# A change to a kernel

A Trainium2 kernel in Tile for eight cores. Each change is traced through the code before it is run; then its result is given, and at the end why.

## The inputs

From the reference program:

~~~python
kernel_name = 'mk_hybrid_d1_jaxref_r8_39ab5f'
~~~

The reference program's inputs, by name, type and shape, before any split over the cores:

~~~text
L0_attn_a_content: bfloat16 [4, 1024, 128]
L0_attn_a_Wq: bfloat16 [128, 128]
L0_attn_a_Wk: bfloat16 [128, 128]
L0_attn_a_Wv: bfloat16 [128, 128]
L0_attn_b_w_qkv: bfloat16 [384, 128]
L0_attn_b_w_out: bfloat16 [128, 128]
L0_attn_b_b_out: bfloat16 [128]
L0_ffn_router_w: bfloat16 [128, 8]
L0_ffn_expert_bias: bfloat16 [8]
L0_ffn_w1: bfloat16 [8, 128, 128]
L0_ffn_w2: bfloat16 [8, 128, 128]
L0_ffn_w3: bfloat16 [8, 128, 128]
L0_ffn_sw1: bfloat16 [128, 128]
L0_ffn_sw2: bfloat16 [128, 128]
L0_ffn_sw3: bfloat16 [128, 128]
~~~

## The kernel

This version passes the check below. Lines that stand in the diff are not repeated here, as marked.

~~~python
import math
import numpy as np
import concourse.bass as bass
import concourse.tile as tile
from concourse import mybir
F32 = mybir.dt.float32
BF16 = mybir.dt.bfloat16
I32 = mybir.dt.int32
U32 = mybir.dt.uint32
ALU = mybir.AluOpType
AF = mybir.ActivationFunctionType
AX = mybir.AxisListType
P = 128
H = 16
HD = 8
NE = 8
EPS = 1e-5
SCALE = HD ** -0.5
GROUPS = [list(range(8))]
def input_shard_spec():
    return {}
def _rope_table():
    inv = (1.0 / 10000.0 ** (np.arange(0, HD, 2, dtype=np.float32) / np.float32(HD))).astype(np.float32)
    t = np.arange(1024, dtype=np.float32)
    fr = t[:, None] * inv[None, :]
    c = np.cos(fr).T.astype(np.float32)
    s = np.sin(fr).T.astype(np.float32)
    cc = np.tile(np.concatenate([c, c], axis=0), (H, 1))
    ss = np.tile(np.concatenate([s, s], axis=0), (H, 1))
    return np.ascontiguousarray(np.stack([cc, ss], axis=1).reshape(P, 2, 2, 512).astype(np.float32))
def kernel(tc, ins, outs):
    nc = tc.nc
    out = outs[0]
    x_in = ins["L0_attn_a_content"].rearrange("b (h n) d -> b h n d", h=2)
    rtab = nc.inline_tensor(_rope_table())
    htab = nc.inline_tensor(np.repeat((np.arange(8) % 2).astype(np.float32), P).reshape(8, P, 1))
# ... lines 37 to 42 stand in the diff
        wk = st.enter_context(tc.sbuf_pool(name="wk", bufs=2))
        pp = st.enter_context(tc.sbuf_pool(name="pp", bufs=8))
        psS = st.enter_context(tc.psum_pool(name="psS", bufs=2))
        psY = st.enter_context(tc.psum_pool(name="psY", bufs=1))
        psH = st.enter_context(tc.psum_pool(name="psH", bufs=3))
        def mps(shape, dt=F32):
            return psH.tile(shape, dt, name="hps", tag="hps")
        def hps(shape, dt=F32):
            return psH.tile(shape, dt, name="hps", tag="hps")
        st.enter_context(tc.manual_schedule())
        ones = cp.tile([P, P], BF16, name="ones")
        ident = cp.tile([P, P], BF16, name="ident")
        identf = cp.tile([P, P], F32, name="identf")
        hmask = cp.tile([P, H, P], BF16, name="hmask")
        iota_e = cp.tile([P, NE], F32, name="iota_e")
        nc.gpsimd.memset(ones[:], 1.0)
        nc.gpsimd.affine_select(out=ident[:], in_=ones[:], pattern=[[-1, P]], compare_op=ALU.is_equal, fill=0.0, base=0, channel_multiplier=1)
        hone = cp.tile([P, H, 1], BF16, name="hone")
        nc.gpsimd.affine_select(out=hone[:], in_=ones[:, 0:H].rearrange("p (h o) -> p h o", o=1), pattern=[[-HD, H], [0, 1]], compare_op=ALU.is_ge, fill=0.0, base=0, channel_multiplier=1)
        nc.gpsimd.affine_select(out=hmask[:], in_=hone[:].broadcast_to([P, H, P]), pattern=[[HD, H], [0, P]], compare_op=ALU.is_ge, fill=0.0, base=HD - 1, channel_multiplier=-1)
        nc.gpsimd.iota(iota_e[:], pattern=[[1, NE]], base=0, channel_multiplier=0, allow_small_or_imprecise_dtypes=True)
        xn = cp.tile([P, 8, P], BF16, name="xn")
        wa = cp.tile([P, 3, P], BF16, name="wa")
        for j, n in ((1, "Wk"), (0, "Wq"), (2, "Wv")):
            nc.scalar.dma_start(out=wa[:, j, :], in_=ins["L0_attn_a_" + n][:, :])
        for b in (0, 2):
            nc.sync.dma_start(out=xn[:, b:b + 2, :], in_=x_in[bass.ds(batch, 1), bass.ds(half, 1), b * P:(b + 2) * P, :].rearrange("o q (b p) d -> p (o q b) d", p=P))
        nc.sync.dma_start(out=xn[:, 4:8, :], in_=x_in[bass.ds(batch, 1), bass.ds(1 - half, 1), :, :].rearrange("o q (b p) d -> p (o q b) d", p=P))
        flag = cp.tile([P, 1], F32, name="flag")
        nc.sync.dma_start(out=flag[:], in_=htab[bass.ds(pid, 1), :, :].rearrange("o p f -> (o p) f"))
        wq_raw = cp.tile([P, 4, P], BF16, name="wq_raw")
        nc.sync.dma_start(out=wq_raw[:, 0:3, :], in_=ins["L0_attn_b_w_qkv"].rearrange("(b e) d -> e b d", e=P))
        nc.sync.dma_start(out=wq_raw[:, 3, :], in_=ins["L0_attn_b_w_out"][:, :])
        rw = cp.tile([P, NE], BF16, name="rw")
        nc.sync.dma_start(out=rw[:], in_=ins["L0_ffn_router_w"][:, :])
        rwf = cp.tile([P, NE], F32, name="rwf")
        ebias = cp.tile([P, NE], F32, name="ebias")
        nc.gpsimd.dma_start(out=ebias[:], in_=ins["L0_ffn_expert_bias"].rearrange("(o e) -> o e", o=1).broadcast_to([P, NE]))
        bout = cp.tile([P, P], F32, name="bout")
        nc.gpsimd.dma_start(out=bout[:], in_=ins["L0_attn_b_b_out"].rearrange("(o e) -> o e", o=1).broadcast_to([P, P]))
        w1 = cp.tile([P, 9, P], BF16, name="w1")
        w3 = cp.tile([P, 9, P], BF16, name="w3")
        w2 = cp.tile([P, 9, P], BF16, name="w2")
        for t, r, sh in ((w1, "L0_ffn_w1", "L0_ffn_sw1"), (w3, "L0_ffn_w3", "L0_ffn_sw3"), (w2, "L0_ffn_w2", "L0_ffn_sw2")):
            nc.sync.dma_start(out=t[:, 8, :], in_=ins[sh][:, :])
            nc.sync.dma_start(out=t[:, 0:8, :], in_=ins[r].rearrange("e d h -> d e h"))
        rope = cp.tile([P, 2, 2, 512], F32, name="rope")
        nc.sync.dma_start(out=rope[:, :, 0, :], in_=rtab[:, :, bass.ds(half, 1), :].rearrange("p a o t -> p a (o t)"))
        nc.sync.dma_start(out=rope[:, :, 1, :], in_=rtab[:, :, bass.ds(1 - half, 1), :].rearrange("p a o t -> p a (o t)"))
        def rsqrt(mv, n):
# ... lines 93 to 121 stand in the diff
            v = cp.tile([P, n, H, HD + 1], BF16, name=name)
            nc.gpsimd.memset(v[:, :, :, HD:HD + 1], 1.0)
            return v
        def normalized(x, mv, r, n):
            res = []
            for b in range(n):
                xl = wk.tile([P, P], BF16, name="xl", tag="xl", bufs=6)
                normalize(xl[:], x[:, b, :], mv, r, b)
                res.append(xl)
            return res
        def transposed(dst, xls, eng):
            pt = mps([P, len(xls), P], BF16)
            for b, xl in enumerate(xls):
                nc.tensor.transpose(out=pt[:, b, :], in_=xl[:], identity=ident[:])
            copy(eng, dst, pt[:].rearrange("p b t -> p (b t)"))
        def copy(eng, o, i):
# ... lines 138 to 170 stand in the diff
            def mm(self, o, l, r):
                if self.t is None:
                    self.t = psY.tile([P, self.n, H, HD + 1], F32, name="y", tag="y")
                b, h, d = o
                nc.tensor.matmul(out=self.t[:, b, h, d], lhsT=l, rhs=r, start=self.first, stop=False, skip_group_check=True)
                self.first = False
        def attention(yb, y0, qm, n, keys, g0=None, opens=False, done=None, before=None):
            nq = n * P
            U = 1024 // nq
            every_d, ones_d, v_d = slice(0, HD + 1), slice(HD, HD + 1), slice(0, HD)
            def values(pt, pd, V, kblk, h0):
                for u in range(U):
                    h = h0 + u
                    for qb in range(n):
                        l = pt[:, u, qb * P:(qb + 1) * P]
                        if g0 is None or kblk is None or kblk < g0 + qb:
                            yb.mm((y0 + qb, h, every_d), l, V[:, h, :])
                        else:
                            yb.mm((y0 + qb, h, ones_d), l, V[:, h, HD:HD + 1])
                            if kblk == g0 + qb:
                                yb.mm((y0 + qb, h, v_d), pd[:, u, :], V[:, h, 0:HD])
            tiles = [(k, h0) for k in keys for h0 in range(0, H, U)]
# ... lines 193 to 220 stand in the diff
            nq = n * P
            mv, r = ln_stats(x, n)
# ... lines 223 to 237 stand in the diff
            g = wk.tile([P, n, NE], BF16, name="g", tag="g")
            mx = wk.tile([P, n], F32, name="mx", tag="mx")
            ex = wk.tile([P, n, NE], F32, name="ex", tag="ex")
            sm = wk.tile([P, n], F32, name="sm", tag="sm")
            sel = wk.tile([P, n, NE], F32, name="sel", tag="sel")
            t8 = wk.tile([P, n, 8], F32, name="t8", tag="t8")
# ... lines 244 to 269 stand in the diff
            h1, h3, tha = {}, {}, {}
            def up(w, es):
                t = hps([P, EG, nq])
                for k, e in enumerate(es):
                    nc.tensor.matmul(out=t[:, k, :], lhsT=w[:, e, :], rhs=xTh[:], start=True, stop=True, skip_group_check=True)
                return t
            def up1(i):
                if i == len(groups) - 1:
                    t = hps([P, 2, nq])
                    for j, w in ((0, w1), (1, w3)):
                        nc.tensor.matmul(out=t[:, j, :], lhsT=w[:, 8, :], rhs=xTh[:], start=True, stop=True, skip_group_check=True)
                    h1[i], h3[i] = t[:, 0:1, :], t[:, 1:2, :]
                else:
                    h1[i] = up(w1, groups[i])[:]
# ... lines 284 to 357 stand in the diff
        qma = [cp.tile([P, H, n * P], BF16, name=f"qma{c}") for c, (b0, n) in enumerate(CHK)]
        wT = cp.tile([P, 4, P], BF16, name="wT")
        wrot = cp.tile([P, 2, P], BF16, name="wrot")
        mv0 = cp.tile([P, 2, 2], F32, name="mv0")
        mv1 = cp.tile([P, 6, 2], F32, name="mv1")
        for b in range(2):
            bn(xn[:, b, :], mv0, b)
        r0 = rsqrt(mv0, 2)
        transposed(xaT[0][:], normalized(xn[:, 0:2, :], mv0, r0, 2), "act")
        def project(c):
            pk = hps([P, 2, 2 * P])
            nc.tensor.matmul(out=pk[:, 0, :], lhsT=wa[:, 1, :], rhs=xaT[c][:], start=True, stop=True, skip_group_check=True)
            if c < 2:
                nc.tensor.matmul(out=pk[:, 1, :], lhsT=wa[:, 0, :], rhs=xaT[c][:], start=True, stop=True, skip_group_check=True)
            return pk
        def values_a(c):
            pv = hps([P, 2, P])
            for b2 in range(2):
                nc.tensor.matmul(out=pv[:, b2, :], lhsT=xaT[c][:, b2 * P:(b2 + 1) * P], rhs=wa[:, 2, :], start=True, stop=True, skip_group_check=True)
# ... lines 377 to 390 stand in the diff
                q_masks(qma[0], qsb0, 2, 4 * i, 4)
        def opening():
            values_a(0)
            for b in range(2, 6):
# ... lines 395 to 431 stand in the diff
        qmb = [cp.tile([P, H, n * P], BF16, name=f"qmb{c}") for c, (b0, n) in enumerate(CHK)]
        every = [cp.tile([P, 8, n * P], BF16, name=f"every{c}") for c, (b0, n) in enumerate(CHK)]
        own_done, all_done = [False] * 3, [False] * 3
        def rotated(dst, xT, j, o, b0, n):
            nq = n * P
            pos = b0 * P
            pk = hps([P, 2, nq])
            nc.tensor.matmul(out=pk[:, 0, :], lhsT=wT[:, j, :], rhs=xT, start=True, stop=True, skip_group_check=True)
# ... lines 440 to 481 stand in the diff
            nc.gpsimd.tensor_tensor(out=x2[c][:], in0=x2[c][:], in1=bout[:].rearrange("p (o d) -> p o d", o=1).broadcast_to([P, n, P]), op=ALU.add)
        every2 = [cp.tile([P, 8, n, P], BF16, name=f"every2_{c}") for c, (b0, n) in enumerate(CHK)]
        def behind_b(yb, y0, c):
# ... lines 485 to 502 stand in the diff
                (recv,) = cc.sems
                cc.remote_dma_broadcast_einops(every2[c][:], xo[:], remote_sem=recv, repeat="R p b f -> S p R b f")
                cc.wait_inc(recv, 16, acquire=[every2[c][:]])
            rows = out.rearrange("b n d -> (b n) d").rearrange("(r k p) d -> k p r d", r=8, p=P)
            for b in range(n):
                nc.sync.dma_start(out=rows[b0 + b], in_=every2[c][:, :, b, :])
        def key_a(k):
            return (lambda: ka[k // 2][:, (k % 2) * P:(k % 2 + 1) * P], lambda: va[k // 2][:, k % 2, :, :], k if k < 4 else None)
# ... lines 511 to 516 stand in the diff
            order = list(range(8))
            if c:
                order.remove(b0)
                order.insert(0, b0)
            attention(yb, 0, lambda c=c: qma[c], n, [key_a(k) for k in order], g0=b0, opens=True,
# ... lines 522 to 529 stand in the diff
                need(all_done if o else own_done, kc)
                last = o == os[-1]
                attention(yb, y0, lambda: qmb[c], CHK[c][1], keys_b(kc, (o,)), opens=kw.get("opens", False) and o == os[0],
                          done=kw.get("done") if last else None)
        yb = YBank(3)
        part(yb, 0, 0, 0, opens=True)
        part(yb, 0, 0, 1)
        part(yb, 2, 1, 0)
        part(yb, 0, 0, 2, done=behind_b(yb, 0, 0))
        part(yb, 2, 1, 1)
        part(yb, 2, 1, 2, done=behind_b(yb, 2, 1))
        yb2 = YBank(1)
# ... lines 542 to 547 stand in the diff
~~~

## The check

Each version is built for the chip and then run in the instruction-level simulator with its race detector on. The run must end, and the outputs must be finite and agree with the reference within bounds. A version can fail by a data race, a semaphore race, a deadlock, NaN or inf, wrong values, a read of memory that it has not written, or a refusal by the build. The simulator fills memory that was never written with NaN and refuses most reads of bytes that still belong to an earlier tile. Tile gives a tile its slot at its first write; tiles of one tag take their slots in the order in which the code first writes them, while other ready work may be reordered; a deadlock over slots is found when the kernel is built.

## Change 1, to the kernel above

~~~diff
--- before.py
+++ after.py
@@ -37,6 +37,21 @@
     pid = nc.sync.partition_id()
     batch, half = pid // 2, pid % 2
     vpid = nc.vector.partition_id()
+    class Vec:
+        def __init__(self):
+            self.now, self.t = 0.0, 0.0
+        def __getattr__(self, name):
+            def call(**kw):
+                size = 1
+                for d in kw["out"].shape[1:]:
+                    size *= d
+                if name == "bn_stats":
+                    size = P
+                fast = name == "tensor_tensor" and size >= 1024 and kw["out"].dtype == BF16
+                self.t = max(self.t, self.now + 0.3) + 0.13 + size * (0.56e-3 if fast else 1.04e-3)
+                return getattr(nc.vector, name)(**kw)
+            return call
+    vec = Vec()
     from contextlib import ExitStack
     with ExitStack() as st:
         cp = st.enter_context(tc.sbuf_pool(name="cp", bufs=1))
@@ -93,29 +108,29 @@
             v = wk.tile([P, n], F32, name="rs_v", tag=f"rs_v{n}")
             y = wk.tile([P, n], F32, name="rs_y", tag=f"rs_y{n}")
             t = wk.tile([P, n], F32, name="rs_t", tag=f"rs_t{n}")
-            nc.vector.tensor_scalar(out=v[:], in0=mv[:, :, 1], scalar1=EPS, scalar2=None, op0=ALU.add)
-            nc.vector.tensor_scalar(out=y[:].bitcast(I32), in0=v[:].bitcast(I32), scalar1=1, scalar2=None, op0=ALU.logical_shift_right)
-            nc.vector.tensor_scalar(out=y[:].bitcast(I32), in0=y[:].bitcast(I32), scalar1=-1.0, scalar2=float(0x5F3759DF), op0=ALU.mult, op1=ALU.add)
+            vec.tensor_scalar(out=v[:], in0=mv[:, :, 1], scalar1=EPS, scalar2=None, op0=ALU.add)
+            vec.tensor_scalar(out=y[:].bitcast(I32), in0=v[:].bitcast(I32), scalar1=1, scalar2=None, op0=ALU.logical_shift_right)
+            vec.tensor_scalar(out=y[:].bitcast(I32), in0=y[:].bitcast(I32), scalar1=-1.0, scalar2=float(0x5F3759DF), op0=ALU.mult, op1=ALU.add)
             for _ in range(2):
-                nc.vector.tensor_tensor(out=t[:], in0=y[:], in1=y[:], op=ALU.mult)
-                nc.vector.scalar_tensor_tensor(out=t[:], in0=t[:], scalar=-0.5, in1=v[:], op0=ALU.mult, op1=ALU.mult)
-                nc.vector.scalar_tensor_tensor(out=y[:], in0=t[:], scalar=1.5, in1=y[:], op0=ALU.add, op1=ALU.mult)
+                vec.tensor_tensor(out=t[:], in0=y[:], in1=y[:], op=ALU.mult)
+                vec.scalar_tensor_tensor(out=t[:], in0=t[:], scalar=-0.5, in1=v[:], op0=ALU.mult, op1=ALU.mult)
+                vec.scalar_tensor_tensor(out=y[:], in0=t[:], scalar=1.5, in1=y[:], op0=ALU.add, op1=ALU.mult)
             return y
         def bn(x, mv, b):
             st6 = wk.tile([P, 6], F32, name="st6", tag="st6", bufs=4)
-            nc.vector.bn_stats(out=st6[:], in_=x)
-            nc.vector.bn_aggr(out=mv[:, b, :], in_=st6[:])
+            vec.bn_stats(out=st6[:], in_=x)
+            vec.bn_aggr(out=mv[:, b, :], in_=st6[:])
         def ln_stats(x, n):
             mv = wk.tile([P, n, 2], F32, name="mv", tag=f"mv_{n}")
             for b in range(n):
                 bn(x[:, b, :], mv, b)
             return mv, rsqrt(mv, n)
         def normalize(dst, x, mv, r, b):
-            nc.vector.tensor_scalar(out=dst, in0=x, scalar1=mv[:, b, 0:1], scalar2=r[:, b:b + 1], op0=ALU.subtract, op1=ALU.mult)
+            vec.tensor_scalar(out=dst, in0=x, scalar1=mv[:, b, 0:1], scalar2=r[:, b:b + 1], op0=ALU.subtract, op1=ALU.mult)
         def q_masks(qm, qsb, n, h0, step):
             hs = slice(h0, h0 + step)
             for b in range(n):
-                nc.vector.tensor_tensor(out=qm[:, hs, b * P:(b + 1) * P],
+                vec.tensor_tensor(out=qm[:, hs, b * P:(b + 1) * P],
                                         in0=qsb[:, b * P:(b + 1) * P].rearrange("p (o t) -> p o t", o=1).broadcast_to([P, step, P]),
                                         in1=hmask[:, hs, :], op=ALU.mult)
         def new_v(name, n):
@@ -138,33 +153,41 @@
             if eng == "act":
                 nc.scalar.activation(out=o, in_=i, func=AF.Copy)
             else:
-                nc.vector.tensor_copy(out=o, in_=i)
+                vec.tensor_copy(out=o, in_=i)
         CHK = [(0, 2), (2, 1), (3, 1)]
         running = []
         pending = []
-        now = [0]
-        last_done = [-9]
+        held = []
+        ticks = [0]
+        y_free = [0.0]
+        NEXT = -1.0
+        DVE = -2.0
         def advance(item):
             try:
-                item[1] = next(item[0]) or 1
+                w = next(item[0])
+                item[1] = vec.now + 0.01 if w == NEXT else vec.t if w == DVE else w
             except StopIteration:
                 running.remove(item)
         def start(gen):
-            item = [gen, 0]
+            item = [gen, 0.0]
             running.append(item)
             advance(item)
-        def tick():
-            now[0] += 1
-            while pending and pending[0][0] <= now[0]:
+        def beside():
+            for item in list(running):
+                if item[1] <= vec.now + 0.15:
+                    advance(item)
+        def act_time(us):
+            vec.now += us
+        def idle():
+            flush_exp()
+            while pending:
                 pending.pop(0)[1]()
-            for item in list(running):
-                item[1] -= 1
-                if item[1] <= 0:
-                    advance(item)
-        def drain(gen=None):
-            while any(gen is None or i[0] is gen for i in running):
-                for item in list(running):
-                    advance(item)
+            item = min(running, key=lambda i: i[1])
+            vec.now = max(vec.now, item[1])
+            advance(item)
+        def flush_exp():
+            while held:
+                held.pop(0)()
         class YBank:
             def __init__(self, n):
                 self.n, self.t, self.first = n, None, True
@@ -193,28 +216,36 @@
             for i, ((kT, V, kblk), h0) in enumerate(tiles):
                 if before:
                     before(i)
+                ticks[0] += 1
                 s = psS.tile([P, U, nq], F32, name="s", tag="s")
                 for u in range(U):
                     nc.tensor.matmul(out=s[:, u, :], lhsT=kT(), rhs=qm()[:, h0 + u, :], start=True, stop=True, skip_group_check=True)
-                pt = pp.tile([P, U, nq], BF16, name="pt", tag="pt")
-                nc.scalar.activation(out=pt[:], in_=s[:], func=AF.Exp, scale=SCALE)
-                pd = None
-                if g0 is not None and kblk is not None and g0 <= kblk < g0 + n:
-                    pd = pp.tile([P, U, P], BF16, name="pd", tag="pd", bufs=4)
-                    q0 = (kblk - g0) * P
-                    nc.gpsimd.affine_select(out=pd[:], in_=pt[:, :, q0:q0 + P], pattern=[[0, U], [1, P]], compare_op=ALU.is_ge,
-                                            fill=0.0, base=0, channel_multiplier=-1)
-                def emit(a=(pt, pd, V, kblk, h0), last=(i == len(tiles) - 1)):
-                    values(a[0], a[1], a[2](), a[3], a[4])
-                    if last and done:
-                        start(done)
-                        last_done[0] = now[0]
-                pending.append([max(now[0] + 3, last_done[0] + 2 if opens and i == 0 else 0), emit])
-                tick()
+                flush_exp()
+                diag = g0 is not None and kblk is not None and g0 <= kblk < g0 + n
+                def exp(s=s, V=V, kblk=kblk, h0=h0, diag=diag, last=(i == len(tiles) - 1), first=(i == 0)):
+                    pt = pp.tile([P, U, nq], BF16, name="pt", tag="pt")
+                    nc.scalar.activation(out=pt[:], in_=s[:], func=AF.Exp, scale=SCALE)
+                    act_time(0.904)
+                    pd = None
+                    if diag:
+                        pd = pp.tile([P, U, P], BF16, name="pd", tag="pd", bufs=4)
+                        q0 = (kblk - g0) * P
+                        nc.gpsimd.affine_select(out=pd[:], in_=pt[:, :, q0:q0 + P], pattern=[[0, U], [1, P]], compare_op=ALU.is_ge,
+                                                fill=0.0, base=0, channel_multiplier=-1)
+                    def emit():
+                        values(pt, pd, V(), kblk, h0)
+                        if last and done:
+                            start(done)
+                            y_free[0] = vec.t
+                    pending.append([ticks[0] + (2 if diag else 0), emit, opens and first])
+                held.append(exp)
+                while pending and pending[0][0] < ticks[0] and not (pending[0][2] and y_free[0] > vec.now + 0.2 and len(pending) < 6):
+                    pending.pop(0)[1]()
+                beside()
         def attn_norm(y, n, dst):
             rc = wk.tile([P, n, H, 1], F32, name="rc", tag=f"rc{n}")
-            nc.vector.reciprocal(out=rc[:], in_=y[:, :, :, HD:HD + 1])
-            nc.vector.tensor_tensor(out=dst.rearrange("p q (h d) -> p (q h) d", h=H),
+            vec.reciprocal(out=rc[:], in_=y[:, :, :, HD:HD + 1])
+            vec.tensor_tensor(out=dst.rearrange("p q (h d) -> p (q h) d", h=H),
                                     in0=y[:, :, :, 0:HD].rearrange("p q h d -> p (q h) d"),
                                     in1=rc[:].rearrange("p q h o -> p (q h) o").broadcast_to([P, n * H, HD]), op=ALU.mult)
         def ffn(x, xo, n, tail=False):
@@ -223,15 +254,15 @@
             xf = wk.tile([P, n, P], F32, name="xf", tag="xf")
             for b in range(n):
                 normalize(xf[:, b, :], x[:, b, :], mv, r, b)
-            yield 3 + n
+            yield DVE
             pt = mps([P, n, P])
             for b in range(n):
                 nc.tensor.transpose(out=pt[:, b, :], in_=xf[:, b, :], identity=identf[:])
             xTf = wk.tile([P, n, P], F32, name="xTf", tag="xTf")
             xTh = wk.tile([P, nq], BF16, name="xTh", tag="xTh")
-            nc.vector.tensor_copy(out=xTf[:], in_=pt[:])
+            vec.tensor_copy(out=xTf[:], in_=pt[:])
             copy("act" if tail else "dve", xTh[:], pt[:].rearrange("p b t -> p (b t)"))
-            yield 2
+            yield DVE
             pl = mps([P, n, NE])
             for b in range(n):
                 nc.tensor.matmul(out=pl[:, b, :], lhsT=xTf[:, b, :], rhs=rwf[:], start=True, stop=True, skip_group_check=True)
@@ -244,26 +275,28 @@
             i8 = wk.tile([P, n, 8], U32, name="i8", tag="i8")
             eq = wk.tile([P, n, 2, NE], F32, name="eq", tag="eq")
             mk = wk.tile([P, n, NE], F32, name="mk", tag="mk")
-            nc.vector.tensor_reduce(out=mx[:], in_=pl[:], axis=AX.X, op=ALU.max, negate=True)
-            def router():
+            vec.tensor_reduce(out=mx[:], in_=pl[:], axis=AX.X, op=ALU.max, negate=True)
+            def router_exp():
                 for b in range(n):
                     nc.scalar.activation(out=ex[:, b, :], in_=pl[:, b, :], func=AF.Exp, bias=mx[:, b:b + 1], accum_out=sm[:, b:b + 1])
-                nc.vector.reciprocal(out=sm[:], in_=sm[:])
+                    act_time(0.25)
+            def router():
+                vec.reciprocal(out=sm[:], in_=sm[:])
                 for b in range(n):
-                    nc.vector.scalar_tensor_tensor(out=sel[:, b, :], in0=ex[:, b, :], scalar=sm[:, b:b + 1], in1=ebias[:], op0=ALU.mult, op1=ALU.add)
+                    vec.scalar_tensor_tensor(out=sel[:, b, :], in0=ex[:, b, :], scalar=sm[:, b:b + 1], in1=ebias[:], op0=ALU.mult, op1=ALU.add)
             def top2():
                 for b in range(n):
-                    nc.vector.max(out=t8[:, b, :], in_=sel[:, b, :])
+                    vec.max(out=t8[:, b, :], in_=sel[:, b, :])
                 for b in range(n):
-                    nc.vector.tensor_scalar(out=ex[:, b, :], in0=ex[:, b, :], scalar1=sm[:, b:b + 1], scalar2=None, op0=ALU.mult)
+                    vec.tensor_scalar(out=ex[:, b, :], in0=ex[:, b, :], scalar1=sm[:, b:b + 1], scalar2=None, op0=ALU.mult)
                 for b in range(n):
-                    nc.vector.max_index(out=i8[:, b, :], in_max=t8[:, b, :], in_values=sel[:, b, :])
+                    vec.max_index(out=i8[:, b, :], in_max=t8[:, b, :], in_values=sel[:, b, :])
             def gates():
                 for b in range(n):
-                    nc.vector.tensor_tensor(out=eq[:, b, :, :], in0=i8[:, b, 0:2].rearrange("p (k o) -> p k o", o=1).broadcast_to([P, 2, NE]),
+                    vec.tensor_tensor(out=eq[:, b, :, :], in0=i8[:, b, 0:2].rearrange("p (k o) -> p k o", o=1).broadcast_to([P, 2, NE]),
                                             in1=iota_e[:].rearrange("p (o e) -> p o e", o=1).broadcast_to([P, 2, NE]), op=ALU.is_equal)
-                nc.vector.tensor_tensor(out=mk[:], in0=eq[:, :, 0, :], in1=eq[:, :, 1, :], op=ALU.add)
-                nc.vector.tensor_tensor(out=g[:], in0=ex[:], in1=mk[:], op=ALU.mult)
+                vec.tensor_tensor(out=mk[:], in0=eq[:, :, 0, :], in1=eq[:, :, 1, :], op=ALU.add)
+                vec.tensor_tensor(out=g[:], in0=ex[:], in1=mk[:], op=ALU.mult)
             hh = wk.tile([P, 9, nq], BF16, name="hh", tag="hh")
             EG = 4 // n
             groups = [list(range(i, i + EG)) for i in range(0, 8, EG)] + [[8]]
@@ -284,74 +317,70 @@
                 ne = len(groups[i])
                 th = wk.tile([P, ne, nq], F32, name="th", tag="th", bufs=3)
                 nc.scalar.activation(out=th[:], in_=h1[i], func=AF.Tanh, scale=0.5)
+                act_time(0.05 + ne * nq * 0.84e-3)
                 tha[i] = th
             def up3(i):
                 if i not in h3:
                     h3[i] = up(w3, groups[i])[:]
             def first(i):
                 a = wk.tile([P, len(groups[i]), nq], F32, name="a", tag="a", bufs=3)
-                nc.vector.scalar_tensor_tensor(out=a[:], in0=tha[i][:], scalar=1.0, in1=h1[i], op0=ALU.add, op1=ALU.mult)
+                vec.scalar_tensor_tensor(out=a[:], in0=tha[i][:], scalar=1.0, in1=h1[i], op0=ALU.add, op1=ALU.mult)
                 tha[i] = a
             def second(i):
                 e0, ne = groups[i][0], len(groups[i])
-                nc.vector.tensor_tensor(out=hh[:, e0:e0 + ne, :], in0=tha[i][:], in1=h3[i], op=ALU.mult)
+                vec.tensor_tensor(out=hh[:, e0:e0 + ne, :], in0=tha[i][:], in1=h3[i], op=ALU.mult)
             def gate(i):
                 gp = hps([P, EG, n, P])
                 for k, e in enumerate(groups[i]):
                     for b in range(n):
                         nc.tensor.matmul(out=gp[:, k, b, :], lhsT=g[:, b, e:e + 1].broadcast_to([P, P]), rhs=ident[:], start=True, stop=True, skip_group_check=True)
                 hs = hh[:, groups[i][0]:groups[i][0] + EG, :]
-                nc.vector.tensor_tensor(out=hs, in0=hs, in1=gp[:].rearrange("p k b t -> p k (b t)"), op=ALU.mult)
+                vec.tensor_tensor(out=hs, in0=hs, in1=gp[:].rearrange("p k b t -> p k (b t)"), op=ALU.mult)
             up1(0)
             up3(0)
+            router_exp()
+            first(0)
+            second(0)
             router()
-            first(0)
+            yield DVE
             top2()
-            second(0)
+            up1(1)
+            up3(1)
+            first(1)
             gates()
-            yield 2
+            second(1)
             if n == 1:
-                up1(1)
-                up3(1)
-                first(1)
-                second(1)
-                yield 1
                 up1(2)
+                yield DVE
+                gate(0)
                 first(2)
                 second(2)
-                yield 2
+                gate(1)
+            else:
+                yield DVE
+                up1(2)
+                up3(2)
                 gate(0)
-                gate(1)
-                yield 3
-            else:
-                up1(1)
-                up3(1)
-                up1(2)
-                first(1)
-                second(1)
                 first(2)
-                yield 4
-                up3(2)
                 second(2)
+                yield DVE
                 up1(3)
                 up3(3)
+                gate(1)
                 first(3)
                 second(3)
-                yield 4
+                yield DVE
                 up1(4)
-                gate(0)
-                gate(1)
+                gate(2)
                 first(4)
                 second(4)
-                yield 3
-                gate(2)
                 gate(3)
-                yield 3
+            yield DVE
             py = mps([P, n, P])
             for b in range(n):
                 for i, e in enumerate([8, 0, 1, 2, 3, 4, 5, 6, 7]):
                     nc.tensor.matmul(out=py[:, b, :], lhsT=hh[:, e, b * P:(b + 1) * P], rhs=w2[:, e, :], start=(i == 0), stop=(i == 8), skip_group_check=True)
-            nc.vector.tensor_tensor(out=xo[:], in0=py[:], in1=x[:], op=ALU.add)
+            vec.tensor_tensor(out=xo[:], in0=py[:], in1=x[:], op=ALU.add)
         xaT = [cp.tile([P, 2 * P], BF16, name=f"xaT{c}") for c in range(4)]
         ka = [cp.tile([P, 2 * P], BF16, name=f"ka{c}") for c in range(4)]
         va = [new_v(f"va{c}", 2) for c in range(4)]
@@ -377,14 +406,14 @@
             dst = va[c][:, :, :, 0:HD].rearrange("p b h d -> p (b h) d")
             src = pv[:].rearrange("p b (h d) -> p (b h) d", h=H)
             if c < 2:
-                nc.vector.tensor_copy(out=dst, in_=src)
+                vec.tensor_copy(out=dst, in_=src)
             else:
-                nc.vector.tensor_scalar(out=dst, in0=src, scalar1=flag[:, 0:1], scalar2=None, op0=ALU.mult)
+                vec.tensor_scalar(out=dst, in0=src, scalar1=flag[:, 0:1], scalar2=None, op0=ALU.mult)
         for b in range(2):
             bn(xn[:, 2 + b, :], mv1, b)
         pk = project(0)
         qsb0 = cp.tile([P, 2 * P], BF16, name="qsb0")
-        nc.vector.tensor_copy(out=qsb0[:], in_=pk[:, 1, :])
+        vec.tensor_copy(out=qsb0[:], in_=pk[:, 1, :])
         nc.scalar.activation(out=ka[0][:], in_=pk[:, 0, :], func=AF.Copy)
         def before_a(i):
             if i < 4:
@@ -395,37 +424,37 @@
                 bn(xn[:, 2 + b, :], mv1, b)
             r1 = rsqrt(mv1, 6)
             xl = normalized(xn[:, 2:4, :], mv1[:, 0:2, :], r1[:, 0:2], 2)
-            yield 4
+            yield DVE
             transposed(xaT[1][:], xl, "dve")
-            yield 2
+            yield DVE
             pk = project(1)
-            nc.vector.tensor_copy(out=ka[1][:], in_=pk[:, 0, :])
+            vec.tensor_copy(out=ka[1][:], in_=pk[:, 0, :])
             qsb = cp.tile([P, 2 * P], BF16, name="qsb1")
-            nc.vector.tensor_copy(out=qsb[:], in_=pk[:, 1, :])
+            vec.tensor_copy(out=qsb[:], in_=pk[:, 1, :])
             values_a(1)
             for c in (2, 3):
                 xl = normalized(xn[:, 2 * c:2 * c + 2, :], mv1[:, 2 * c - 2:2 * c, :], r1[:, 2 * c - 2:2 * c], 2)
-                yield 2
+                yield DVE
                 transposed(xaT[c][:], xl, "dve")
-                yield 2
+                yield DVE
                 pk = project(c)
-                nc.vector.tensor_copy(out=ka[c][:], in_=pk[:, 0, :])
+                vec.tensor_copy(out=ka[c][:], in_=pk[:, 0, :])
                 values_a(c)
             for b in range(2):
                 q_masks(qma[1 + b], qsb[:, b * P:(b + 1) * P], 1, 0, 16)
             nc.gpsimd.tensor_copy(out=identf[:], in_=ident[:])
             nc.gpsimd.tensor_copy(out=rwf[:], in_=rw[:])
             nc.gpsimd.tensor_scalar(out=w2[:], in0=w2[:], scalar1=0.5, scalar2=None, op0=ALU.mult)
-            yield 2
+            yield DVE
             pw = mps([P, 4, P], BF16)
             for j in range(4):
                 nc.tensor.transpose(out=pw[:, j, :], in_=wq_raw[:, j, :], identity=ident[:])
-            nc.vector.tensor_copy(out=wT[:], in_=pw[:])
+            vec.tensor_copy(out=wT[:], in_=pw[:])
             for j in range(2):
                 src = wT[:, j, :].rearrange("p (h a i) -> p h a i", h=H, a=2)
                 dst = wrot[:, j, :].rearrange("p (h a i) -> p h a i", h=H, a=2)
-                nc.vector.tensor_scalar(out=dst[:, :, 0, :], in0=src[:, :, 1, :], scalar1=-1.0, scalar2=None, op0=ALU.mult)
-                nc.vector.tensor_copy(out=dst[:, :, 1, :], in_=src[:, :, 0, :])
+                vec.tensor_scalar(out=dst[:, :, 0, :], in0=src[:, :, 1, :], scalar1=-1.0, scalar2=None, op0=ALU.mult)
+                vec.tensor_copy(out=dst[:, :, 1, :], in_=src[:, :, 0, :])
         x2 = [cp.tile([P, n, P], F32, name=f"x2_{c}") for c, (b0, n) in enumerate(CHK)]
         kb_t = [[cp.tile([P, n * P], BF16, name=f"kb{o}{c}") for c, (b0, n) in enumerate(CHK)] for o in range(2)]
         vb_t = [[new_v(f"vb{o}{c}", n) for c, (b0, n) in enumerate(CHK)] for o in range(2)]
@@ -440,42 +469,43 @@
             nc.tensor.matmul(out=pk[:, 1, :], lhsT=wrot[:, j, :], rhs=xT, start=True, stop=True, skip_group_check=True)
             t1 = wk.tile([P, nq], F32, name="t1", tag="t1")
             t2 = wk.tile([P, nq], F32, name="t2", tag="t2")
-            nc.vector.tensor_tensor(out=t1[:], in0=pk[:, 0, :], in1=rope[:, 0, o, pos:pos + nq], op=ALU.mult)
-            nc.vector.tensor_tensor(out=t2[:], in0=pk[:, 1, :], in1=rope[:, 1, o, pos:pos + nq], op=ALU.mult)
-            nc.vector.tensor_tensor(out=dst, in0=t1[:], in1=t2[:], op=ALU.add)
+            vec.tensor_tensor(out=t1[:], in0=pk[:, 0, :], in1=rope[:, 0, o, pos:pos + nq], op=ALU.mult)
+            vec.tensor_tensor(out=t2[:], in0=pk[:, 1, :], in1=rope[:, 1, o, pos:pos + nq], op=ALU.mult)
+            vec.tensor_tensor(out=dst, in0=t1[:], in1=t2[:], op=ALU.add)
         def values_b(xT, o, c, n):
             pv = hps([P, n, P])
             for b2 in range(n):
                 nc.tensor.matmul(out=pv[:, b2, :], lhsT=xT[:, b2 * P:(b2 + 1) * P], rhs=wT[:, 2, :], start=True, stop=True, skip_group_check=True)
-            nc.vector.tensor_copy(out=vb_t[o][c][:, :, :, 0:HD].rearrange("p b h d -> p (b h) d"), in_=pv[:].rearrange("p b (h d) -> p (b h) d", h=H))
+            vec.tensor_copy(out=vb_t[o][c][:, :, :, 0:HD].rearrange("p b h d -> p (b h) d"), in_=pv[:].rearrange("p b (h d) -> p (b h) d", h=H))
         def behind_a(yb, c):
             b0, n = CHK[c]
             at = wk.tile([P, n, P], F32, name="at", tag="at")
             attn_norm(yb.t, n, at[:])
             x1 = wk.tile([P, n, P], F32, name="x1", tag="x1")
-            nc.vector.tensor_tensor(out=x1[:], in0=at[:], in1=xn[:, b0:b0 + n, :], op=ALU.add)
+            vec.tensor_tensor(out=x1[:], in0=at[:], in1=xn[:, b0:b0 + n, :], op=ALU.add)
             yield from ffn(x1, x2[c], n)
             mv, r = ln_stats(x2[c], n)
             xls = normalized(x2[c], mv, r, n)
-            yield 4
+            yield DVE
             xbT = cp.tile([P, n * P], BF16, name=f"xbT{c}")
             transposed(xbT[:], xls, "dve")
             with tc.collective(replica_groups=GROUPS, shared_outs=[every[c][:]], sems=1) as cc:
                 (recv,) = cc.sems
                 cc.remote_dma_broadcast_einops(every[c][:], xbT[:], remote_sem=recv, repeat="R p f -> S p R f")
                 cc.wait_inc(recv, 16, acquire=[every[c][:]])
-            yield 2
+            landed = vec.t + 4.0
+            yield DVE
             rotated(kb_t[0][c][:], xbT[:], 1, 0, b0, n)
             qsb = wk.tile([P, n * P], BF16, name="qsb", tag="qsb")
             rotated(qsb[:], xbT[:], 0, 0, b0, n)
             values_b(xbT, 0, c, n)
-            yield 2
+            yield DVE
             q_masks(qmb[c], qsb, n, 0, 16)
             own_done[c] = True
-            yield 1
+            yield max(vec.t, landed)
             xoT = cp.tile([P, n * P], BF16, name=f"xoT{c}")
-            nc.vector.tensor_copy(out=xoT[:], in_=every[c][:].rearrange("p (a b) t -> p a b t", b=2)[:, bass.ds(vpid // 2, 1), bass.ds(1 - vpid % 2, 1), :].rearrange("p a b t -> p (a b t)"))
-            yield 2
+            vec.tensor_copy(out=xoT[:], in_=every[c][:].rearrange("p (a b) t -> p a b t", b=2)[:, bass.ds(vpid // 2, 1), bass.ds(1 - vpid % 2, 1), :].rearrange("p a b t -> p (a b t)"))
+            yield DVE
             rotated(kb_t[1][c][:], xoT[:], 1, 1, b0, n)
             values_b(xoT, 1, c, n)
             all_done[c] = True
@@ -485,18 +515,18 @@
             b0, n = CHK[c]
             at = wk.tile([P, n, P], BF16, name="atb", tag="atb")
             attn_norm(yb.t[:, y0:y0 + n], n, at[:])
-            yield 2
+            yield DVE
             pt = mps([P, n, P], BF16)
             for b in range(n):
                 nc.tensor.transpose(out=pt[:, b, :], in_=at[:, b, :], identity=ident[:])
             oT = wk.tile([P, n, P], BF16, name="oT", tag="oT")
-            nc.vector.tensor_copy(out=oT[:], in_=pt[:])
-            yield 1
+            vec.tensor_copy(out=oT[:], in_=pt[:])
+            yield DVE
             po = mps([P, n, P])
             x3 = wk.tile([P, n, P], F32, name="x3", tag="x3")
             for b in range(n):
                 nc.tensor.matmul(out=po[:, b, :], lhsT=oT[:, b, :], rhs=wT[:, 3, :], start=True, stop=True, skip_group_check=True)
-            nc.vector.tensor_tensor(out=x3[:], in0=po[:], in1=x2[c][:], op=ALU.add)
+            vec.tensor_tensor(out=x3[:], in0=po[:], in1=x2[c][:], op=ALU.add)
             xo = cp.tile([P, n, P], BF16, name=f"xo{c}")
             yield from ffn(x3, xo, n, tail=(c == 2))
             with tc.collective(replica_groups=GROUPS, shared_outs=[every2[c][:]], sems=1) as cc:
@@ -511,6 +541,7 @@
         def keys_b(c, os=(0, 1)):
             return [(lambda o=o, b=b: kb_t[o][c][:, b * P:(b + 1) * P], lambda o=o, b=b: vb_t[o][c][:, b, :, :], None)
                     for o in os for b in range(CHK[c][1])]
+        vec.now = vec.t
         start(opening())
         for c, (b0, n) in enumerate(CHK):
             yb = YBank(n)
@@ -522,8 +553,7 @@
                       done=behind_a(yb, c), before=before_a if c == 0 else None)
         def need(flags, c):
             while not flags[c]:
-                for item in list(running):
-                    advance(item)
+                idle()
         def part(yb, y0, c, kc, os=(0, 1), **kw):
             need(own_done, c)
             for o in os:
@@ -542,6 +572,5 @@
         part(yb2, 0, 2, 0, opens=True)
         part(yb2, 0, 2, 1)
         part(yb2, 0, 2, 2, done=behind_b(yb2, 0, 2))
-        while pending:
-            pending.pop(0)[1]()
-        drain()
+        while held or pending or running:
+            idle() if running else (flush_exp(), [p[1]() for p in [pending.pop(0)]])
~~~

### Trace

**Step 1. The hunks in order.**
- `Vec` wraps `nc.vector`. It keeps two Python numbers, `now` (modelled ScalarE time) and `t` (modelled VectorE time), and forwards each call.
- `rsqrt`, `bn`, `ln_stats`, `normalize`, `q_masks`: `nc.vector` becomes `vec`; operands are unchanged.
- Scheduler: `tick`/`drain` go; `beside`, `idle`, `flush_exp`, `held`, `y_free` come. Generators wake on modelled time instead of tick counts.
- `attention`: the exp of tile i is held until after the score matmuls of tile i+1 (tags `s`, `pt`, `pd`). Emits run by `ticks`.
- `ffn`: yields become `DVE`; `router_exp` is split off; `up1`/`up3`/`gate` are reordered (tag `hps`, 3 slots).
- `values_a`, `opening`, `rotated`, `behind_a`, `behind_b`: wrapped calls, `yield DVE`, and a `landed` estimate.
- Main program: `vec.now = vec.t` before `start(opening())`; `need` uses `idle`; the tail loop is new.

**Step 2. The `Vec` wrapper.** Every converted call passes `out=` by keyword, so `kw["out"].shape` exists. Sizes are static ints. `return getattr(nc.vector, name)(**kw)` forwards the same operands to the same engine, so no new legality question arises. Only the emission order can differ.

**Step 3. The held exp and the `psS` slots.** `psS` has 2 buffers. At trip 0, s0 is written and held. At trip 1, s1 is written, then `flush_exp()` issues exp 0, which reads s0. At trip 2, s2 wants the slot of s0, whose reader exp 0 is already in the ScalarE stream and depends on nothing later. At most two `s` tiles are open in code order, so this closes. The closure `def exp(s=s, V=V, ...)` binds its loop values as defaults. `pt` and `pd` are locals of `exp`, so `emit` sees the right pair.

**Step 4. `pp` slots.** A `pt` lives from its exp to its emit. The hold on an opening tile ends when `len(pending) < 6` turns false, so about six `pt` are pending against 8 buffers. `pd` has 4 buffers, and the diagonal adds only 2 ticks. No excess is seen.

**Step 5. When does `opening` run?** The old code used `yield 4`, then `yield 2`. The first resume came at tile 3, and the second, with `project(1)`, at tile 5. The question is whether `project(1)` still comes before the tile that reads `ka[1]`.

First the reader. For c = 0, `order = list(range(8))` and n = 2, so `U = 1024 // 256 = 4`. Each key therefore has 16/4 = 4 tiles: k=0 takes tiles 0–3, k=1 tiles 4–7, k=2 tiles 8–11. `key_a(2)` gives `ka[k // 2]`, that is `ka[1][:, 0:P]`. The score matmul evaluates `lhsT=kT()` directly at trip 8.

Next the writer. The only write of `ka[1]` is `vec.tensor_copy(out=ka[1][:], in_=pk[:, 0, :])`, after the second yield of `opening`.

**Step 6. The model by hand, with time 0 at `vec.now = vec.t`.** `start(opening())` runs to the first yield:
- `values_a(0)` copies 256 elements: 0.3 + 0.13 + 0.266 = 0.70.
- Four `bn`: each 0.263 + 0.132, together 1.58, giving 2.28.
- `rsqrt(mv1, 6)`: nine calls of 0.136, giving 3.50.
- `normalized` on two blocks: 2 × 0.263, giving 4.03.

The item wakes at 4.03.

Each of trips 0–3 first calls `before_a(i)`, which issues two `q_masks` multiplies of 4 × 128 = 512 elements. The fast case needs `size >= 1024`, so each costs 0.13 + 0.532 = 0.66. Four trips add 5.30, so `vec.t` becomes 9.33.

At trip i, `flush_exp` has run i exps, so at `beside()` `vec.now` is 0.904·i. Trip 4: 3.62 + 0.15 = 3.77, below 4.03. Trip 5: 4.52, so the item advances. It issues the transposes and a 256-element copy, and `vec.t` becomes 9.73. The next `yield DVE` sets the wake time to 9.73.

Trip 8: 7.23 + 0.15 = 7.38, not enough. Trip 10: 9.04 + 0.15 = 9.19, not enough. Trip 11: 9.94, so the item advances. `project(1)` and the copy into `ka[1]` are emitted at the end of trip 11.

**Step 7. Does another line emit it earlier?** `need` and `idle()` are called only from `part` and the tail loop, not inside `attention`. `before_a` contains only the masks. `beside()` advances solely by `item[1] <= vec.now + 0.15`. Within these trips only the exp raises `vec.now`, as no `ffn` is running yet. Even with the fast rate for the masks, the wake time would be about 7.8, reached at trip 9, after trip 8. So the matmuls of tiles 8–11 stand in the program ahead of any write to `ka[1]`.

Tile orders accesses by what is traced before them. A read with no earlier writer gets no read-after-write dependency, and the later copy can only be ordered behind the read. On TensorE the Trainium skill states that matmuls start and complete in program order, so `project(1)`'s matmul cannot precede them either. The score matmul thus reads a key tile that nothing has written.

**Step 8. Remaining places, briefly.** `values(pt, pd, V(), ...)` for k=2 reads `va[1]`, which is written in the same late segment after `ka[1]`; tile 8's exp is flushed at trip 9 and its emit would also need care. In `ffn` with n = 1, `up1(2)` leaves an `hps` tile open across `yield DVE`. With n = 2, `up1(2)`, `up3(2)` and `gate(0)` fill all three slots before `first(2)`. A paused n = 1 generator beside that segment would close a cycle of waits. By the model, `behind_b(1)` starts some eight tiles after `behind_b(0)`, so its open tile likely meets only the latter's last segments. This stays possible, not shown.

The `landed` value is only an emission estimate; `cc.wait_inc(..., acquire=[every[c][:]])` still orders the data. The tail loop ends when `held`, `pending` and `running` are empty.

**Step 9. Weighing.** The certain fault is met first, in the first attention block: `ka[1]` is read at trip 8 and written at trip 11, on every schedule, as the order is fixed in Python. The expected form is a read of memory never written. The builder might instead stop on a tile with no slot at its read, which the printed lines do not decide. The slot cycle in `ffn` ranks behind it.

Verdict before the run: it reads memory that it has not written, or goes out of bounds (chance of passing: 9 in 100).

### Result

The version read memory that it had not written, or went out of bounds.

~~~text
concourse.bass_interp.WorkerFailure: Worker process crashed during simulation: 1 (exit code 1), 2 (exit code 1), 3 (exit code 1), 4 (exit code 1), 5 (exit code 1), 6 (exit code 1), 7 (exit code 1), 8 (exit code 1)
Worker 1 raised RuntimeError: Attempt to read data for sbuf tensor ka1_168 (id: 29) accessed memory that's uninitialized
(The other workers' errors are in this exception's `raised`, and on stderr.)
~~~

## Trying a fix

Steps 5 to 7 found this fault. `ka1` in the message is `ka[1]`: the score matmul of trip 8 evaluates `kT()`, while the modelled wake brings the copy only at trip 11. A repair must hold each key chunk's first score tile until `opening` has emitted that chunk; a `before_a` guard covers all three.

~~~diff
--- before.py
+++ after.py
@@ -416,7 +416,10 @@
         vec.tensor_copy(out=qsb0[:], in_=pk[:, 1, :])
         nc.scalar.activation(out=ka[0][:], in_=pk[:, 0, :], func=AF.Copy)
+        ready = [0]
         def before_a(i):
             if i < 4:
                 q_masks(qma[0], qsb0, 2, 4 * i, 4)
+            while ready[0] < i // 8:
+                idle()
         def opening():
             values_a(0)
@@ -433,4 +436,5 @@
             vec.tensor_copy(out=qsb[:], in_=pk[:, 1, :])
             values_a(1)
+            ready[0] = 1
             for c in (2, 3):
                 xl = normalized(xn[:, 2 * c:2 * c + 2, :], mv1[:, 2 * c - 2:2 * c, :], r1[:, 2 * c - 2:2 * c], 2)
@@ -441,4 +445,5 @@
                 vec.tensor_copy(out=ka[c][:], in_=pk[:, 0, :])
                 values_a(c)
+                ready[0] = c
             for b in range(2):
                 q_masks(qma[1 + b], qsb[:, b * P:(b + 1) * P], 1, 0, 16)
~~~

Each chunk spans eight tiles, so trips 8, 16 and 24 cannot pass before `ka` and `va` 1, 2 and 3 are emitted. The segment of chunk 3 also emits `qma[1]` and `qma[2]`. `idle()` first emits the held exp and pending values, which use chunks already ready. The main risk is the `hps` tile of `up1(2)`, left open across a yield when n is 1: beside an n = 2 segment it could close a slot cycle. The modelled spacing makes that less likely. Chance of passing: 66 in 100.

The patched version passed the check.

The pass confirms that key reads traced ahead of `opening`'s writes were the fault; the patched version was not run on a chip. The guard cures it and keeps the modelled schedule. Where it fires, `idle()` emits the held exp and all pending values before the next score matmuls, so their lag is given up there. `wT`, read in `rotated`, has no such guard and rests on resumption order; the slot worry about `up1(2)` was not tested alone.

## Why change 1 failed

The deciding rule comes from the code and the message: a read traced before its first writer has no write to depend on. Before the change the tick counts protected these lines: `yield 4`, then `yield 2`, emitted `project(1)` and its copy at the end of trip 5. A chip would be harmed (not run): the scores would use stale bytes and enter the softmax sums.

The trace in hindsight. The right cause was reached, decided by steps 5 and 6; their times and trips recount exactly, as do the old resumes at tiles 3 and 5.

Step 8 is false where it has the values of k=2 depend on the late segment ("for k=2 reads `va[1]`, which is written in the same late segment"). With g0 = 0 and n = 2, `kblk < g0 + qb` fails for both query blocks, so only `V[:, h, HD:HD + 1]` is read, the column that `nc.gpsimd.memset` fills when the tile is made.

The result settles the doubt of step 9: the build did not stop. Since the failing version reached the simulator, the slot cycle suspected in step 8 did not occur in it. The patched version leaves those `ffn` lines as they were and passed, so it did not occur there either.

To carry over. When a generator's resumption changes from fixed tick counts to modelled time, run the model up to the first consumer of each buffer it fills, and look for a line that forces the write to be emitted before that read.
